# A change to a kernel

A Trainium2 kernel in raw Bass. Each change is traced through the code before it is run; then its result is given, and at the end why.

## The inputs

From the reference program:

~~~python
kernel_name = 'mk_prb_d1_jaxref_r4_85c1eb'
~~~

The reference program's inputs, by name, type and shape:

~~~text
L0_attn_x: float32 [4, 512, 512]
L0_attn_w_in: float32 [512, 2320]
L0_attn_conv_w: float32 [1280, 4]
L0_attn_conv_b: float32 [1280]
L0_attn_dt_bias: float32 [16]
L0_attn_A_log: float32 [16]
L0_attn_D: float32 [16]
L0_attn_norm_w: float32 [1024]
L0_attn_w_out: float32 [1024, 512]
L0_ffn_W1: float32 [2048, 512]
L0_ffn_W2: float32 [512, 2048]
L0_ffn_W3: float32 [2048, 512]
~~~

## The kernel

This version passes the check below. Parts that the changes do not touch are left out, as marked.

~~~python
import numpy as np
import concourse.bass as bass
from concourse import mybir
from contextlib import ExitStack
FP32, FP16, BF16, I32 = mybir.dt.float32, mybir.dt.float16, mybir.dt.bfloat16, mybir.dt.int32
ALU, ACT, AX = mybir.AluOpType, mybir.ActivationFunctionType, mybir.AxisListType
P = 128
NB, L, D = 4, 512, 512
KD = D // P
E, NH, HD, NS = 1024, 16, 64, 128
QE = E // P
CONV = E + 2 * NS
MC, MZ = CONV // P, E // P
TAPS = 4
NC = L // P
HF = 2048
JF = HF // P
# ... lines 18 to 20 left out
NT = MC + MZ + 2 * JF
PARTS, W2R = 5, 4
AHEAD = 3
FREE_BANK = 3
DT = 2 * E + 2 * NS
B_TILE, C_TILE = QE, QE + 1
CONV_ORDER = [B_TILE, C_TILE] + list(range(QE))
G0 = 4
# ... lines 29 to 49 stand in the diff
    "X": (3, 11, 18, 29),
    "S": (6, 12, 20, 27),
    "R": (8, 16, 24, 35),
    "E": (None, 6, 14, 22),
    "Y": (6, 14, 22, 32),
# ... lines 55 to 60 stand in the diff
def first_front():
    tokens = []
    for t in FIRST:
        head = t if t in ("G1S", "G1N") or not t[-1].isdigit() else t[:-1]
        i = 0 if head == t else int(t[-1])
        tokens.append(("C", B_TILE) if t == "B" else ("C", C_TILE) if t == "C" else (head, i))
    return tokens
def make_schedule(b):
    tiles = [(k, j) for j in range(JF) for k in "AU"] + [("G", j) for j in range(JF)]
# ... lines 70 to 74 left out
    else:
        for f in FRONT:
# ... lines 77 to 79 left out
            else:
                seq.append((f, (convs if f == "C" else gates).pop(0)))
            if seq[-1] == ("C", C_TILE):
                seq.append(("E", 0))
    steps = [(at if b else PREP_FIRST.get(kind, at), 0, (kind, b + 1)) for kind, at in PREP_AT.items() if b + 1 < NB]
# ... lines 85 to 90 left out
    for at, _, item in sorted(steps):
# ... lines 92 to 107 left out
    at = SCHEDULES[b].index(("T", 0))
# ... lines 109 to 135 left out
    for quad in range(4):
# ... lines 137 to 144 left out
        self.sem, self.per_batch, self.start = sem, per_batch, start
    def at(self, nb, i):
        assert nb * self.per_batch + self.start + i >= 0
        return nb * self.per_batch + (self.start + i + 1)
class Steps:
    def __init__(self, sem):
        self.sem, self.n = sem, 0
    def step(self, ins):
        ins.then_inc(self.sem, 1)
        self.n += 1
        return self.n
def build(nc, x, w_in, w_dt, w1, w3, w2, w_out, conv_w, conv_b, dt_bias, a_log, d_cols, norm_w, consts, out):
# ... lines 157 to 162 left out
    with ctx:
        def sb(name, shape, dt=FP32):
            return ctx.enter_context(nc.sbuf_tensor(name, shape, dt))
        def sem(name):
            return ctx.enter_context(nc.semaphore(name))
        con = sb("con", [P, 4 * P])
        ident, tri_le, tri_gt, ones = (con[:, i * P:(i + 1) * P] for i in range(4))
# ... lines 170 to 175 left out
        cw, cb = sb("cw", [P, MC, TAPS]), sb("cb", [P, MC])
# ... lines 177 to 180 left out
        row_sq = sb("row_sq", [P, 50])
        SQ_G0, SQ_G1, SQ_WO, SQ_Q, SQ_FREE, SQ_W2 = 0, 4, 9, 18, 34, 40
        nws = sb("nws", [P, QE])
        pool_mark, first = sb("pool_mark", [P, 1]), sb("first", [P, 1])
# ... lines 185 to 191 stand in the diff
            a = arena[:, used[0]:used[0] + words]
            used[0] += words
            return a if dt == FP32 else a.bitcast(dt)
        def cut(v, n):
            return v.rearrange("p (a b) -> p a b", a=n)
        def at(start, words):
            return arena[:, start:start + words]
        hid_at = used[0]
        hid_hi, hid_lo = cut(view(JF * L // 2, FP16), JF), cut(view(JF * L // 2, FP16), JF)
        XT = cut(view(MC * L), MC)
        gz = cut(view(MZ * L), MZ)
        csbc_at = used[0]
        csbc, Eb = cut(view(NH * P), NH), cut(view(NH * P), NH)
# ... lines 205 to 212 stand in the diff
        yl = cut(view(E // 2, FP16), QE)
        raw_at = used[0]
        raw = [cut(view(KD * P), KD) for _ in range(2)]
        parts = [view(KD * P, FP16) for _ in range(PARTS)]
        part_hi = [cut(v[:, 0:KD * P], KD) for v in parts]
        part_lo = [cut(v[:, KD * P:2 * KD * P], KD) for v in parts]
        tb = [view(L) for _ in range(2)]
        acc_at = used[0]
        acc = [view(L) for _ in range(2)]
        hs_at = used[0]
        hs = [view(L) for _ in range(2)]
        w2s_at = used[0]
        w2s = [cut(view(D, FP16), 2) for _ in range(W2R)]
        xraw_at = used[0]
        xraw = cut(view(NC * D), NC)
        racc_at = used[0]
        racc = cut(view(NC * D), NC)
        xr_at = used[0]
        xr = [view(D) for _ in range(2)]
# ... lines 232 to 239 left out
        TILE = KD * P
        CHUNK = 4 * TILE
# ... lines 242 to 246 left out
        sq_act = [at(a, CHUNK // 2).bitcast(BF16) for a in (xr_at, acc_at)]
# ... lines 248 to 259 left out
        def raw_load_view(quad, kind):
            if quad in (4, 7):
                return w2s_raw[:, kind]
            if quad == 6:
                return raw_pair if kind == 0 else hid_raw[:, :, 7]
            first = 5 if quad == 5 else 2 * quad
            return hid_raw[:, kind, first:first + 2]
        def front_raw(p):
            return raw[p] if p < 2 else staged[:, p - 2, :].rearrange("p (k m) -> p k m", k=KD)
        def raw_tile(p):
            if p < N_FRONT:
                return front_raw(p)
            quad, n = divmod(p - N_FRONT, 4)
            return raw_load_view(quad, n % 2)[:, n // 2].rearrange("p (k m) -> p k m", k=KD)
        ps = ctx.enter_context(nc.psum_tensor("ps", [P, 8 * L], FP32))
        def bank(i, n=1):
            return ps[:, i * L:(i + n) * L]
# ... lines 277 to 280 left out
        d_w2r = [sem(f"d_w2r{k}") for k in range(JF // 2)]
# ... lines 282 to 284 left out
        d_quad = [sem(f"d_quad{i}") for i in range(QUADS)]
# ... lines 286 to 290 left out
        sq_g0, sq_g1, sq_g1_pool, sq_g1_dve, sq_wo = (
            sem(n) for n in ("sq_g0", "sq_g1", "sq_g1_pool", "sq_g1_dve", "sq_wo"))
# ... lines 293 to 295 left out
        scale_g0, scale_g1, scale_13, scale_w2, scale_wo = (
            sem(n) for n in ("scale_g0", "scale_g1", "scale_13", "scale_w2", "scale_wo"))
        sq_quads, quad_sums, sq_w2_dve = sem("sq_quads"), sem("quad_sums"), sem("sq_w2_dve")
# ... lines 299 to 303 left out
        def signal(name, per_batch, start=0):
            signals.append(Signal(sem(name), per_batch, start))
            return signals[-1]
# ... lines 307 to 312 left out
        xt_done = signal("xt_done", MC, 1)
# ... lines 314 to 323 left out
        pe_tot = signal("pe_tot", NC)
# ... lines 325 to 343 left out
        sqr_ok = signal("sqr_ok", NC)
        mean_read = signal("mean_read", NC)
        yscl_ok = signal("yscl_ok", NC)
# ... lines 347 to 352 stand in the diff
        xh_ok = signal("xh_ok", NC)
        xl_ok = signal("xl_ok", NC)
        pe_dt = signal("pe_dt", 1)
# ... lines 356 to 359 left out
        dt_a = signal("dt_a", 1)
        pe_sums = signal("pe_sums", 1)
        pe_cst = signal("pe_cst", 1)
# ... lines 363 to 369 stand in the diff
        def weight_tile(key):
            kind, i = key
            return w1[i] if kind == "A" else w3[i]
# ... lines 373 to 376 left out
        def out_bank(c):
            return (bank(FREE_BANK), bank(FREE_BANK)) if c < NC - 1 else (bank(5), bank(5))
        block = ctx.enter_context(nc.Block())
        def quad_tile(quad, kind, n):
            return N_FRONT + 4 * quad + 2 * n + kind
        def load_raw(sp, quad, kind):
            if quad < 4:
                sp.wait_ge(w_lo.sem, w_lo.at(0, 8 * kind + 2 * quad + 3))
            elif quad == 5:
                sp.wait_ge(w_lo.sem, w_lo.at(0, quad_tile(3, kind, 0)))
            elif quad == 6:
                sp.wait_ge(w_lo.sem, w_lo.at(0, 1 if kind == 0 else quad_tile(3, 1, 1)))
            elif quad == 7:
                sp.wait_ge(w_lo.sem, w_lo.at(0, quad_tile(4, kind, 1)))
            src = (w1, w3)[kind]
            sp.dma_start(raw_load_view(quad, kind), src[2 * quad:2 * quad + 2].rearrange("n p c -> p n c")).then_inc(d_quad[quad], 16)
# ... lines 393 to 413 left out
        def _(sp):
# ... lines 415 to 419 left out
            for k, (lo, hi) in enumerate(G1_PIECES):
                sp.dma_start(staged[:, lo - 2:hi - 2, :], w_in[lo:hi].rearrange("n p c -> p n c")).then_inc(d_g1[k], 16)
# ... lines 422 to 426 left out
            for b in range(NB):
                for kind, i in SCHEDULES[b]:
# ... lines 429 to 444 left out
                    elif kind == "HL":
                        sp.wait_ge(esub_ok.sem, esub_ok.at(0, NC - 1))
                        for s in range(2):
                            sp.wait_ge(d_mid[s], 16 * (JF // 4))
# ... lines 449 to 464 left out
                    elif kind == "U" and i >= JF - W2R and b > 0:
                        if b == 1 and i == JF - W2R:
                            for s in range(W2R):
                                sp.wait_ge(d_w2st[s], 16 * (JF // W2R))
# ... lines 469 to 476 left out
        def three(out_ap, lhs, rhs, n):
            for i in range(n):
                for s, (a, c) in enumerate(((0, 0), (0, 1), (1, 0))):
                    ins = nc.tensor.matmul(out_ap, lhs(i, a), rhs(i, c), start=(i == 0 and s == 0),
# ... lines 481 to 484 left out
        def pe_transposes(pe, nb, quarters=range(NC)):
            for t in quarters:
# ... lines 487 to 494 left out
                for k in range(KD):
                    ins = nc.tensor.transpose(xt_bank(nb, t)[:, k * P:(k + 1) * P], xraw[:, t, k * P:(k + 1) * P], ident)
                ins.then_inc(pe_xt.sem, 1)
        def pe_dt_proj(pe, nb):
# ... lines 499 to 502 left out
            for t in range(NC):
                ins = three(bank(6)[:, t * NH:(t + 1) * NH], lambda k, a: xs[a][:, k, t * P:(t + 1) * P],
                            lambda k, c: ws[c][:, k, :], KD)
            ins.then_inc(pe_dt.sem, 1)
        def pe_cumsums(pe, nb):
# ... lines 508 to 510 left out
            nc.tensor.matmul(bank(7)[:, 2 * W4:3 * W4], ones, av, start=True, stop=True).then_inc(pe_sums.sem, 1)
            for t in range(NC):
                ins = nc.tensor.matmul(bank(6)[0:NH, t * P:(t + 1) * P], av[:, t * NH:(t + 1) * NH], tri_le,
                                       start=True, stop=True)
            ins.then_inc(pe_cst.sem, 1)
        def pe_norm(pe, lo, hi, done, start=True):
            nc.tensor.matmul(bank(FREE_BANK)[:, 0:hi - lo], ones, row_sq[:, lo:hi], start=start, stop=True).then_inc(done, 1)
        @block.tensor
        def _(pe):
# ... lines 520 to 532 left out
            for b in range(NB):
                def claim(key):
# ... lines 535 to 539 left out
                    elif bank_no >= 4 and b > 0:
                        pe.wait_ge(mamba_evac.sem, mamba_evac.at(b, -1))
                        if b == 1:
                            pe.wait_ge(evac.sem, evicted(0, ("H", JF - 1)))
                    return bank(bank_no)
                def project(key):
                    p = POS[b][key]
                    if b == 0 and p == 0:
                        to, terms = claim(key), ((part_hi[0], xh), (part_lo[0], xh), (part_hi[0], xl))
                        pe.wait_ge(xh_ok.sem, xh_ok.at(0, NC - 1))
                        pe.wait_ge(w_hi.sem, w_hi.at(0, 0))
                        for s, (w, v) in enumerate(terms):
# ... lines 552 to 555 left out
                            for k in range(KD):
                                ins = nc.tensor.matmul(to, w[:, k, :], v[:, k, :], start=(s == 0 and k == 0),
                                                       stop=(s == 2 and k == KD - 1))
                        ins.then_inc(tile_done.sem, 1)
# ... lines 560 to 564 left out
                    to = claim(key)
                    w = (part_hi[p % PARTS], part_lo[p % PARTS])
                    three(to, lambda k, a: w[a][:, k, :], lambda k, c: xs[c][:, k, :], KD).then_inc(tile_done.sem, 1)
                for kind, i in SCHEDULES[b]:
# ... lines 569 to 572 left out
                    elif kind == "G1N":
                        pe.wait_ge(scale_g0, 1)
                        pe.wait_ge(sq_g1, G1_ACT)
# ... lines 576 to 578 left out
                        for n in range(4):
                            nc.tensor.matmul(bank(FREE_BANK), ones16, sq_pool[0][:, n * TILE:(n + 1) * TILE], start=(n == 0),
                                             stop=False)
                        pe_norm(pe, SQ_G1, SQ_G1 + 4, norm_sums, start=False)
                    elif kind == "F":
# ... lines 584 to 589 left out
                        for n in range(2):
                            ins = nc.tensor.matmul(bank(6 + n), had_a, w2_raw[:, (2 * i + n) * D:(2 * i + n + 1) * D], start=True, stop=True)
                        ins.then_inc(f_done, 1)
                    elif kind == "QS":
                        if i == 0:
# ... lines 595 to 613 stand in the diff
                        if i == 0:
                            pe.wait_ge(scale_w2, 1)
                            pe.wait_ge(xdt_ok.sem, xdt_ok.at(0, NC - 1))
                        else:
                            pe.wait_ge(evac.sem, evicted(0, ("H", i - 1)))
# ... lines 619 to 625 stand in the diff
                        pe.wait_ge(xt_done.sem, xt_done.at(b, MC - 1))
                        if c == 0:
                            pe.wait_ge(evac.sem, evicted(b, last_in(b, 4, 5)))
# ... lines 629 to 635 left out
                        for q in range(QE):
                            ins = nc.tensor.transpose(bank(4, 2)[:, q * P:(q + 1) * P], XT[:, q, cols], ident)
                        ins.then_inc(pe_x.sem, 1)
# ... lines 639 to 641 left out
                    elif kind == "S":
                        pe.wait_ge(bs_ok.sem, bs_ok.at(b, c))
                        pe.wait_ge(gm_ok.sem, gm_ok.at(b, c))
                        if c > 0:
# ... lines 646 to 649 left out
                            for q in range(QE):
                                ins = nc.tensor.matmul(bank(6, 2)[:, q * P:(q + 1) * P], state[:, q * P:(q + 1) * P],
                                                       XT[:, C_TILE, cols], start=True, stop=True)
                            ins.then_inc(pe_off.sem, 1)
                        if c < NC - 1:
                            pe.wait_ge(xdec_ok.sem, xdec_ok.at(b, c))
                            for h in range(2):
                                ins = nc.tensor.matmul(bank(4 + h), Bs, Xdec[:, h * L:(h + 1) * L], start=True, stop=True)
                            ins.then_inc(pe_state.sem, 1)
                    elif kind == "Y":
# ... lines 660 to 662 left out
                        for h in range(NH):
                            r, q = HD * (h % 2), h // 2
                            ins = nc.tensor.matmul(bank(6, 2)[r:r + HD, q * P:(q + 1) * P], Xdt[:, h * HD:(h + 1) * HD],
                                                   Eb[:, h, :], start=True, stop=True)
                        ins.then_inc(pe_diag.sem, 1)
                    elif kind == "N":
                        pe.wait_ge(sq_ok.sem, sq_ok.at(b, c))
                        if c == 0:
                            pe.wait_ge(ffn_evac.sem, ffn_evac.at(b, FREE_BANK - NC))
                            if b == 0:
                                pe.wait_ge(scale_wo, 1)
                        else:
                            pe.wait_ge(mamba_evac.sem, mamba_evac.at(b, c - 1))
# ... lines 676 to 681 stand in the diff
                            pe.wait_ge(wo_l, QE)
                        pe.wait_ge(yl_ok.sem, yl_ok.at(b, c))
                        pe.wait_ge(mean_read.sem, mean_read.at(b, c))
                        ys = (yh, yl)
                        three(out_bank(c)[1], lambda q, a: ys[a][:, q, :], lambda q, d: wos[d][:, q, :], QE).then_inc(pe_wout.sem, 1)
                    elif kind == "G":
                        pe.wait_ge(hid_l.sem, hid_l.at(b, i))
                        if b == 0:
                            pe.wait_ge(evac.sem, evicted(0, ("H", i)))
                        else:
                            pe.wait_ge(d_w2s[i % W2R], ((b - 1) * (JF // W2R) + (i // W2R + 1)) * 16)
                        hw = (hid_hi, hid_lo)
                        for t in (0, FREE_BANK, 1, 2):
                            if i == 0 and t == FREE_BANK:
                                pe.wait_ge(mamba_evac.sem, mamba_evac.at(b, NC - 2))
                            elif i == 0:
                                pe.wait_ge(evac.sem, evicted(b, STREAMS[b][NT - 1]))
                            for s, (a, d) in enumerate(((0, 0), (0, 1), (1, 0))):
                                ins = nc.tensor.matmul(bank(t), hw[a][:, i, t * P:(t + 1) * P], w2s[i % W2R][:, d, :],
                                                       start=(i == 0 and s == 0), stop=(i == JF - 1 and s == 2),
                                                       skip_group_check=True)
                        ins.then_inc(w2_used.sem, 1)
                    elif kind == "XT":
                        pe.wait_ge(diag_read.sem, diag_read.at(b, NC - 1))
                        pe.wait_ge(mamba_evac.sem, mamba_evac.at(b, NC - 1))
# ... lines 707 to 743 left out
        def _(act):
# ... lines 745 to 754 left out
            def square(junk, w, column, done):
                nc.scalar.activation(junk, w, ACT.Square, accum_out=row_sq[:, column:column + 1]).then_inc(done, 1)
# ... lines 757 to 764 left out
            def split_hi(p):
                if p < N_FRONT:
                    act.wait_ge(scale_g0 if p < G0 else scale_g1, 1)
                else:
                    act.wait_ge(scale_13, SUMS_OF[(p - N_FRONT) // 4] + 1)
# ... lines 770 to 782 left out
            for k in range(1):
                act.wait_ge(d_g1[k], 16)
                act.wait_ge(sq_g0 if k == 0 else sq_g1, 3 if k == 0 else k)
                square(sq_act[0], staged[:, G1_PIECES[k][0] - 2:G1_PIECES[k][1] - 2, :].rearrange("p n c -> p (n c)"), SQ_G1 + k, sq_g1)
            for b in range(NB):
                def tanh_slot(key):
# ... lines 789 to 794 left out
                    if kind == "C":
                        act.wait_ge(xt_done.sem, xt_done.at(b, C_ORDER[i]))
# ... lines 797 to 799 left out
                def finish(key):
# ... lines 801 to 803 left out
                    if kind == "C":
                        n = C_ORDER[i]
                        act.wait_ge(tile_done.sem, tile_done.at(b, p))
                        act.wait_ge(xt_done.sem, xt_done.at(b, max(n - 2, -1)))
# ... lines 808 to 820 left out
                    if p > 0 and STREAMS[b][p - 1][0] == "C":
# ... lines 822 to 825 left out
                for kind, i in SCHEDULES[b]:
# ... lines 827 to 832 left out
                    elif kind == "G1S":
                        act.wait_ge(d_g1[1], 16)
                        act.wait_ge(sq_g1, 1)
# ... lines 836 to 855 stand in the diff
                        act.wait_ge(f_done, i + 1)
                        nc.scalar.activation(w2m[i % 2], bank(6, 2), ACT.Copy).then_inc(f_out_ok, 1)
                        if i % 2 == 0:
# ... lines 859 to 861 left out
                    elif kind == "H":
# ... lines 863 to 870 left out
                    elif kind == "WOQ":
# ... lines 872 to 874 left out
                        nc.scalar.activation(wo_junk, wo_raw[:, i, :], ACT.Square, scale=nw[:, i:i + 1],
                                             accum_out=row_sq[:, SQ_WO + i:SQ_WO + i + 1]).then_inc(sq_wo, 1)
                    elif kind == "WOH":
                        act.wait_ge(scale_wo, 1)
                        nc.scalar.activation(wo_hi[:, i, :], wo_raw[:, i, :], ACT.Copy, scale=nws[:, i:i + 1]).then_inc(wo_h, 1)
                    elif kind == "E":
                        if b == 0 and c == 0:
                            act.wait_ge(f_done, JF // 2)
                            act.wait_ge(sq_w2_dve, JF // 4)
                        elif b == 1 and c == 0:
                            act.wait_ge(h_done, JF)
# ... lines 886 to 889 left out
                        if c > 0:
                            act.wait_ge(t1_ok.sem, t1_ok.at(b, c - 2))
                            for r in range(2):
                                act.dma_start(ecsb[HD * r:HD * r + HD, :].rearrange("p (q l) -> p q l", q=QE),
# ... lines 894 to 900 stand in the diff
                        nc.scalar.activation(Bs, bank(6)[:, 0:P], ACT.Copy).then_inc(bs_ok.sem, 1)
                    elif kind == "X":
                        act.wait_ge(emin_ok.sem, emin_ok.at(b, c))
                        nc.scalar.activation(Eb, Eb, ACT.Exp).then_inc(eexp_ok.sem, 1)
                    elif kind == "S":
# ... lines 906 to 908 left out
                    elif kind == "Y":
                        if b == 0 and c == 0:
                            act.wait_ge(d_mid[0], 16 * (JF // 4))
                        act.wait_ge(ygate_ok.sem, ygate_ok.at(b, c))
                        nc.scalar.activation(t1, y, ACT.Square, accum_out=ssum).then_inc(sq_ok.sem, 1)
                    elif kind == "N":
                        act.wait_ge(yscl_ok.sem, yscl_ok.at(b, c))
                        act.wait_ge(pe_wout.sem, pe_wout.at(b, c - 1))
                        nc.scalar.activation(yh, y.rearrange("p (q l) -> p q l", q=QE), ACT.Copy, scale=yscl).then_inc(yh_ok.sem, 1)
# ... lines 918 to 926 left out
        def rsqrt(dve, steps, v, r, tmp, vh):
            k = steps.step(nc.vector.tensor_scalar(tmp.bitcast(I32), v.bitcast(I32), 1, None, ALU.logical_shift_right))
            steps.step(nc.vector.tensor_scalar(vh, v, -0.5, None, ALU.mult))
            dve.wait_ge(steps.sem, k)
            k = steps.step(nc.vector.tensor_scalar(r.bitcast(I32), tmp.bitcast(I32), -1, 0x5F3759DF, ALU.mult, ALU.add))
            for _ in range(3):
                dve.wait_ge(steps.sem, k)
                k = steps.step(nc.vector.tensor_tensor(tmp, r, r, ALU.mult))
                dve.wait_ge(steps.sem, k)
                k = steps.step(nc.vector.tensor_tensor(tmp, tmp, vh, ALU.mult))
                dve.wait_ge(steps.sem, k)
                k = steps.step(nc.vector.scalar_tensor_tensor(out=r, in0=tmp, scalar=1.5, in1=r, op0=ALU.add, op1=ALU.mult))
            dve.wait_ge(steps.sem, k)
# ... lines 940 to 964 left out
        def dve_dt(dve, steps, nb):
            dve.wait_ge(pe_dt.sem, pe_dt.at(nb, 0))
            nc.vector.scalar_tensor_tensor(out=heads(dr), in0=heads(bank(6)[:, 0:W4]), scalar=f_in[:, 0:1],
                                           in1=dtb[:].unsqueeze(1).to_broadcast([P, NC, NH]), op0=ALU.mult,
                                           op1=ALU.add).then_inc(dt_raw.sem, 1)
            dve.wait_ge(dt_exp.sem, dt_exp.at(nb, 0))
            nc.vector.tensor_scalar(du, de, 1.0, None, ALU.add).then_inc(dt_u.sem, 1)
# ... lines 972 to 984 left out
        def _(dve):
            steps = Steps(dve_steps)
            nc.vector.memset(row_sq[:], 2.0 ** -60).then_inc(guards, 1)
# ... lines 988 to 1001 left out
            for t in range(NC - 1):
                nc.vector.tensor_scalar(xraw[:, t, :], xraw[:, t, :], rstd[:, t:t + 1], nmr[:, t:t + 1], ALU.mult,
                                        ALU.add).then_inc(xn_dve, 1)
# ... lines 1005 to 1031 left out
            nc.vector.tensor_copy(ones16, ones).then_inc(ones16_ok, 1)
# ... lines 1033 to 1035 left out
            lo, hi = G1_PIECES[G1_DVE]
            w = staged[:, lo - 2:hi - 2, :].rearrange("p n c -> p (n c)")
            nc.vector.scalar_tensor_tensor(out=sq_pool[1][:, 0:(hi - lo) * TILE], in0=w, scalar=1.0, in1=w, op0=ALU.mult, op1=ALU.mult,
                                           accum_out=row_sq[:, SQ_G1 + 2:SQ_G1 + 3]).then_inc(sq_g1_dve, 1)
            for b in range(NB):
                def silu_conv(key):
                    n = TANH[b][key]
                    dve.wait_ge(tanh_ok.sem, tanh_ok.at(b, n))
                    nc.vector.scalar_tensor_tensor(out=XT[:, key[1], :], in0=tb[n % 2], scalar=1.0,
                                                   in1=acc[C_ORDER[key[1]] % 2], op0=ALU.add,
                                                   op1=ALU.mult).then_inc(xt_done.sem, 1)
                def finish(key):
# ... lines 1048 to 1051 left out
                    if kind == "C":
# ... lines 1053 to 1059 left out
                        for s in range(1, TAPS):
                            ins = nc.vector.scalar_tensor_tensor(out=a[:, s:L], in0=src[:, 0:L - s],
# ... lines 1062 to 1068 left out
                        ins.then_inc(evac.sem, 1)
                    elif kind == "Z":
                        dve.wait_ge(tanh_ok.sem, tanh_ok.at(b, tanh[key]))
                        nc.vector.scalar_tensor_tensor(out=gz[:, i, :], in0=tb[tanh[key] % 2], scalar=1.0, in1=src,
                                                       op0=ALU.add, op1=ALU.mult).then_inc(evac.sem, 1)
                    elif kind == "A":
                        dve.wait_ge(tanh_ok.sem, tanh_ok.at(b, tanh[key]))
                        dve.wait_ge(hid_l.sem, hid_l.at(b, max(i - 2, -1)))
                        nc.vector.scalar_tensor_tensor(out=hs[i % 2], in0=tb[tanh[key] % 2], scalar=1.0, in1=src,
                                                       op0=ALU.add, op1=ALU.mult).then_inc(evac.sem, 1)
# ... lines 1079 to 1085 left out
                for kind, i in SCHEDULES[b]:
                    c = i
                    if kind in WEIGHTS:
# ... lines 1089 to 1093 left out
                        if kind != "C" and p > 1 and STREAMS[b][p - 2][0] == "C":
                            silu_conv(STREAMS[b][p - 2])
                    elif kind == "G1S":
                        dve.wait_ge(norm_sums, 2)
                        to_scale(IN1, bank(FREE_BANK), ALU.add)
# ... lines 1099 to 1103 left out
                    elif kind == "F":
                        if i % 2 == 1:
                            dve.wait_ge(d_w2r[i], 16)
                            if i == 1:
                                dve.wait_ge(norm_sums, 2)
                            nc.vector.scalar_tensor_tensor(out=w2_junk, in0=w2_pair[i], scalar=1.0, in1=w2_pair[i], op0=ALU.mult,
                                                           op1=ALU.mult, accum_out=row_sq[:, SQ_W2 + i:SQ_W2 + i + 1]).then_inc(sq_w2_dve, 1)
# ... lines 1111 to 1120 stand in the diff
                                                ALU.mult).then_inc(scale_13, 1)
                    elif kind == "W2S":
                        quads = slice(W13, W13 + QUADS)
                        steps.step(nc.vector.tensor_reduce(out=top[:, 0:1], in_=scl[:, quads], axis=AX.X, op=ALU.min))
                        k = steps.step(nc.vector.tensor_reduce(out=top[:, 1:2], in_=inv[:, quads], axis=AX.X, op=ALU.max))
# ... lines 1126 to 1134 left out
                    elif kind == "H":
# ... lines 1136 to 1138 left out
                    elif kind == "WOS":
# ... lines 1140 to 1147 left out
                    elif kind == "T":
                        if b == 0 and c == 0:
                            dve.wait_ge(sq_w2, JF // 4)
# ... lines 1151 to 1166 left out
                    elif kind == "R":
                        if 0 < c < NC - 1:
                            dve.wait_ge(pe_state.sem, pe_state.at(b, c))
                            dve.wait_ge(sdec_ok.sem, sdec_ok.at(b, c - 1))
                            nc.vector.tensor_tensor(state, bank(4, 2), state, ALU.add).then_inc(state_ok.sem, 1)
                    elif kind == "Y":
# ... lines 1173 to 1177 left out
                        nc.vector.tensor_tensor(y, bank(6, 2), XD, ALU.add).then_inc(diag_read.sem, 1)
# ... lines 1179 to 1182 left out
                    elif kind == "Q":
                        dve.wait_ge(sq_ok.sem, sq_ok.at(b, c))
                        nc.vector.tensor_reduce(out=sqr, in_=t1.rearrange("p (q l) -> p l q", q=QE), axis=AX.X,
                                                op=ALU.add).then_inc(sqr_ok.sem, 1)
                    elif kind == "N":
                        dve.wait_ge(pe_tot.sem, pe_tot.at(b, c))
                        k = steps.step(nc.vector.tensor_copy(ytot, out_bank(c)[0][:, 0:1]))
                        dve.wait_ge(steps.sem, k)
                        k = steps.step(nc.vector.tensor_scalar(yhalf.bitcast(I32), ytot.bitcast(I32), 1, 0x3F800000,
                                                               ALU.logical_shift_right, ALU.bitwise_and))
                        dve.wait_ge(steps.sem, k)
                        nc.vector.tensor_scalar(yscl.bitcast(I32), yhalf.bitcast(I32), -1, 204 << 23, ALU.mult,
                                                ALU.add).then_inc(yscl_ok.sem, 1)
                        steps.step(nc.vector.tensor_scalar(yinv.bitcast(I32), yhalf.bitcast(I32), 1, 50 << 23, ALU.mult, ALU.add))
                    elif kind == "V":
                        y3 = y.rearrange("p (q l) -> p q l", q=QE)
                        dve.wait_ge(yh_ok.sem, yh_ok.at(b, c))
                        nc.vector.scalar_tensor_tensor(out=yl, in0=y3, scalar=yscl, in1=yh, op0=ALU.mult,
                                                       op1=ALU.subtract).then_inc(yl_ok.sem, 1)
# ... lines 1202 to 1213 stand in the diff
                            dve.wait_ge(d_out, b * (NC * 16) + 1)
                        nc.vector.scalar_tensor_tensor(out=racc[:, c, :], in0=out_bank(c)[1], scalar=row[:, 0:1], in1=xr[c % 2],
                                                       op0=ALU.mult, op1=ALU.add).then_inc(mamba_evac.sem, 1)
# ... lines 1217 to 1221 left out
                    elif kind == "DT":
                        dve_dt(dve, steps, i)
                    elif kind == "OUT":
                        dve.wait_ge(w2_used.sem, w2_used.at(b, JF - 1))
                        dve.wait_ge(mamba_evac.sem, mamba_evac.at(b, NC - 1))
                        for t in range(NC):
                            nc.vector.scalar_tensor_tensor(out=racc[:, t, :], in0=bank(t), scalar=f_w2[:, 0:1],
# ... lines 1229 to 1234 stand in the diff
                                    ALU.add).then_inc(xn_pool, 1)
            pool.wait_ge(d_g1[G1_POOL], 16)
            for n, tile in enumerate(range(*G1_PIECES[G1_POOL])):
                w = staged[:, tile - 2, :]
                nc.gpsimd.tensor_tensor(sq_pool[0][:, n * TILE:(n + 1) * TILE], w, w, ALU.mult).then_inc(sq_g1_pool, 1)
            for b in range(NB):
                for kind, i in SCHEDULES[b]:
# ... lines 1242 to 1245 left out
                    elif kind == "E":
                        pool.wait_ge(d_csbc, (b * NC + (c + 1)) * 16)
                        if b == 0 and c == 0:
                            pool.wait_ge(f_done, JF // 2)
                            pool.wait_ge(sq_w2, JF // 4)
                            pool.wait_ge(sq_w2_dve, JF // 4)
# ... lines 1252 to 1256 left out
                        nc.gpsimd.tensor_tensor(pool_mark[:], ones[:, 0:1], ones[:, 0:1], ALU.mult)
                        nc.gpsimd.tensor_scalar(Eb, Eb, 0.0, -3.0e38, ALU.min, ALU.max).then_inc(emin_ok.sem, 1)
                    elif kind == "T":
                        pool.wait_ge(xt_done.sem, xt_done.at(b, MC - 1))
                        if b == 0 and c == 0:
                            pool.wait_ge(d_mid[1], 16 * (JF // 4))
                        pool.wait_ge(diag_read.sem, diag_read.at(b, c - 1))
                        nc.gpsimd.tensor_tensor(XD.rearrange("p (q l) -> p q l", q=QE), XT[:, 0:QE, c * P:(c + 1) * P],
                                                dcol[:].unsqueeze(2).to_broadcast([P, QE, P]), ALU.mult).then_inc(xd_ok.sem, 1)
                        if c < NC - 1:
                            pool.wait_ge(xdt_ok.sem, xdt_ok.at(b, c))
# ... lines 1268 to 1273 stand in the diff
                        nc.gpsimd.tensor_tensor(XD, XD, t1, ALU.add).then_inc(t2_ok.sem, 1)
                        if c < NC - 1:
                            nc.gpsimd.tensor_tensor(state.rearrange("p (h d) -> p h d", h=NH), state.rearrange("p (h d) -> p h d", h=NH),
                                                    tot[:, c * NH:(c + 1) * NH].unsqueeze(2).to_broadcast([P, NH, HD]),
                                                    ALU.mult).then_inc(sdec_ok.sem, 1)
def constants():
# ... lines 1280 to 1282 left out
    return np.concatenate([np.eye(P), k[:, None] <= k[None, :], k[:, None] > k[None, :],
                           np.ones((P, P)), signs, sixteen], axis=1).astype(np.float32)
def kernel(L0_attn_x, L0_attn_w_in, L0_attn_conv_w, L0_attn_conv_b, L0_attn_dt_bias, L0_attn_A_log, L0_attn_D,
# ... lines 1286 to 1292 left out
    in_columns = [E + i * P if kind == "C" else i * P for kind, i in STREAMS[0][:N_FRONT]]
# ... lines 1294 to 1319 left out
~~~

## The check

Each version is built for the chip and then run in the instruction-level simulator with its race detector on. The run must end, and the outputs must be finite and agree with the reference within bounds. A version can fail by a data race, a semaphore race, a deadlock, NaN or inf, wrong values, a read of memory that it has not written, or a refusal by the build. The simulator fills memory that was never written with NaN and refuses most reads of bytes that still belong to an earlier tile. The race detector takes semaphore waits and drains, with what follows from them, as order. Queue order serves between TensorE's matmuls and transposes, except in the row-tile case below; on another engine it does not order a compute instruction's write after an earlier compute instruction's read, whatever the distance. It also counts as data races, when nothing orders them, two engines on one PSUM bank and 32-partition quadrant, reads included; two matmuls from different row tiles of one tiling mode into one bank and quadrant; and two Pool instructions in which different Q7 cores both read or both write the same 16 partitions, the cores being counted from each operand's start partition. A wait on an engine's compute instruction covers its earlier compute instructions. Most reads of SBUF or PSUM bytes last written under another tensor's name are refused, padding included.

## Change 1, to the kernel above

~~~diff
--- before.py
+++ after.py
@@ -29,21 +29,23 @@
 N_FRONT = MC + MZ
 G1_PIECES = ((4, 8), (8, 12), (12, 16), (16, 18))
 QUADS = 2 * JF // 4
-QUAD_SUMS = ((0,), (1,), (2, 3, 4), (5, 6), (7,))
-QUAD_SQUARES = ((0,), (1,), (2, 3, 4), (5,), (6,), (7,))
+QUAD_SUMS = ((0,), (1,), (2,), (3, 4), (5,), (6,), (7,))
+QUADS_EARLY = 4
 SUMS_OF = {q: n for n, quads in enumerate(QUAD_SUMS) for q in quads}
 G1_ACT, G1_POOL, G1_DVE = 2, 2, 3
 WARM = (32, 8)
-FIRST = ("B G1S C C0 G1N C1 Z0 DT C2 Z1 C3 Z2 SUM F0 C4 F1 Z3 F2 C5 F3 Z4 SQ0 F4 C6 F5 WOL Z5 QS0 F6 C7 SQ1 F7 Z6 E0 Z7 QS1 SQ2 A0").split()
+FIRST = ("B G1S C C0 G1N C1 Z0 DT C2 Z1 C3 Z2 SUM C4 Z3 F0 C5 F1 Z4 SQ0 F2 C6 F3 Z5 F4 QS0 C7 F5 SQ1 Z6 F6 Z7 F7 QS1 E0 A0").split()
 SPLITS = {0: ()}
 FRONT = "CZCCZCZCZCZCPCZCZCPZ"
-FIRST_AT = ([("WOQ", q, q // 2 + 1) for q in range(8)] + [("WOS", 0, 6)] +
-            [("WOH", q, at) for q, at in enumerate((7, 7, 8, 8, 9, 10, 11, 12))] +
-            [("QS", 2, 2), ("SQ", 3, 13), ("SQ", 4, 15), ("QS", 3, 16), ("SQ", 5, 19), ("QS", 4, 23)] +
-            [("XL", 0, 15), ("HL", 0, 28), ("W2S", 0, 26)] +
-            [("H", j, 30 + j) for j in range(JF)])
-STEP_FIRST = {"T": (3, 11, 19, 28), "X": (4, 14, 22, 31), "S": (6, 14, 22, 32), "R": (8, 17, 25, 35), "E": (None, 8, 16, 24),
-              "Y": (8, 16, 24, 34), "N": (10, 18, 26, 36), "Q": (10, 18, 26, 36), "V": (12, 20, 28, 38), "W": (14, 22, 30, 40)}
+FIRST_AT = ([("WOL", 0, 1)] + [("WOQ", q, q // 2 + 4) for q in range(8)] + [("WOS", 0, 9)] +
+            [("WOH", q, at) for q, at in enumerate((10, 10, 11, 11, 12, 13, 14, 15))] +
+            [("SQ", 2, 1), ("QS", 2, 3), ("SQ", 3, 4), ("SQ", 4, 5), ("QS", 3, 7), ("SQ", 5, 12), ("QS", 4, 13), ("SQ", 6, 15),
+             ("QS", 5, 18), ("SQ", 7, 19), ("QS", 6, 20)] +
+            [("XL", 0, 17), ("HL", 0, 28), ("W2S", 0, 25)] +
+            [("H", j, at) for j, at in enumerate((30, 31, 32, 33, 34, 35, 35, 38, 39, 40, 41, 42, 43, 44, 45, 46))])
+STEP_FIRST = {"T": (4, 12, 20, 29), "X": (6, 15, 23, 32), "S": (7, 15, 23, 33), "R": (9, 18, 26, 35), "E": (None, 10, 18, 26),
+              "Y": (9, 17, 25, 34), "N": (12, 19, 27, 36), "Q": (12, 19, 27, 36), "V": (14, 21, 29, 38), "W": (16, 23, 30, 40),
+              "ROW": (15, 22, 30, 39)}
 PREP_FIRST = {"LN": 35, "XT": 42, "DT": 43, "SUM": 48}
 STEP_AT = {
     "T": (3, 7, 17, 26),
@@ -55,6 +57,7 @@
     "N": (8, 16, 24, 34),
     "Q": (8, 16, 24, 34),
     "V": (10, 18, 26, 36),
+    "ROW": (11, 19, 27, 37),
     "W": (12, 20, 28, 38),
 }
 PREP_AT = {"LN": 35, "XT": 40, "DT": 41, "SUM": 48}
@@ -185,7 +188,7 @@
         f_in, f_half0, f_half, f_out, f_w2 = (sb(n, [P, 1]) for n in ("f_in", "f_half0", "f_half", "f_out", "f_w2"))
         f_13, f_had = sb("f_13", [P, QUADS]), sb("f_had", [P, QUADS])
         top = sb("top", [P, 2])
-        arena_words = 45669
+        arena_words = 45670
         arena = sb("arena", [P, arena_words])
         used = [0]
         def view(words, dt=FP32):
@@ -205,8 +208,8 @@
         Xdt_at = used[0]
         Xdt, Xdec, ecsb, state, t1, XD, y = (view(E) for _ in range(7))
         Bs, Gm = view(P), view(P)
-        sqr, small = view(P), view(8)
-        ssum, ytot, yhalf, yscl, yinv, nv, nr, ntmp = (small[:, i:i + 1] for i in range(8))
+        sqr, small = view(P), view(9)
+        ssum, ytot, yhalf, yscl, yinv, nv, nr, ntmp, nmh = (small[:, i:i + 1] for i in range(9))
         row = view(1)
         yh = cut(view(E // 2, FP16), QE)
         yl_at = used[0]
@@ -347,6 +350,8 @@
         yh_ok = signal("yh_ok", NC)
         yl_ok = signal("yl_ok", NC)
         mamba_evac = signal("mamba_evac", NC, 1)
+        guess_ok = signal("guess_ok", NC)
+        root_ok = signal("root_ok", NC)
         ln_ok = signal("ln_ok", 1)
         xn_ok = signal("xn_ok", NC)
         pe_xt = signal("pe_xt", NC)
@@ -363,7 +368,7 @@
         sums_ok = signal("sums_ok", 1)
         cst_ok = signal("cst_ok", 1)
         ecst_ok = signal("ecst_ok", 1)
-        dve_steps, act_steps = sem("dve_steps"), sem("act_steps")
+        dve_steps, act_steps, pool_steps = sem("dve_steps"), sem("act_steps"), sem("pool_steps")
         N_PAR = 6
         def evicted(b, key):
             return evac.at(0, EVICTION[b, key])
@@ -595,19 +600,19 @@
                             pe.wait_ge(scale_g1, 1)
                         else:
                             pe.wait_ge(scale_13, i)
-                        if i == 2:
+                        if i == 3:
                             pe.wait_ge(sq_w2, JF // 4)
                             pe.wait_ge(sq_w2_dve, JF // 4)
-                        elif i == 3:
+                        elif i in (4, 6):
+                            pe.wait_ge(yscl_ok.sem, yscl_ok.at(0, (i - 4) // 2))
+                        elif i == 5:
                             pe.wait_ge(mamba_evac.sem, mamba_evac.at(0, 0))
-                        elif i == 4:
-                            pe.wait_ge(mamba_evac.sem, mamba_evac.at(0, 1))
                         pe.wait_ge(sq_quads, 2 * (QUAD_SUMS[i][-1] + 1))
                         lo, n = QUAD_SUMS[i][0], len(QUAD_SUMS[i])
                         to = bank(FREE_BANK)
-                        nc.tensor.matmul(to[:, 0:2 * n], ones, row_sq[:, SQ_Q + 2 * lo:SQ_Q + 2 * (lo + n)], start=True, stop=False)
-                        ins = nc.tensor.matmul(to[:, 0:2 * n], ones, row_sq[:, SQ_FREE:SQ_FREE + 2 * n], start=False, stop=True)
-                        if i == 2:
+                        nc.tensor.matmul(to[:, 2:2 + 2 * n], ones, row_sq[:, SQ_Q + 2 * lo:SQ_Q + 2 * (lo + n)], start=True, stop=False)
+                        ins = nc.tensor.matmul(to[:, 2:2 + 2 * n], ones, row_sq[:, SQ_FREE:SQ_FREE + 2 * n], start=False, stop=True)
+                        if i == 3:
                             ins = nc.tensor.matmul(to[:, 8:17], ones, row_sq[:, SQ_W2:SQ_W2 + 9], start=True, stop=True)
                         ins.then_inc(quad_sums, 1)
                     elif kind == "H":
@@ -619,7 +624,7 @@
                         pe.wait_ge(d_h[i % W2R], 16 * (i // W2R + 1))
                         nc.tensor.matmul(bank(4), had_b, h_raw[i % W2R], start=True, stop=True).then_inc(h_done, 1)
                     elif kind == "WOS":
-                        pe.wait_ge(scale_13, 3)
+                        pe.wait_ge(scale_13, 4)
                         pe.wait_ge(sq_wo, QE)
                         pe_norm(pe, SQ_WO, SQ_WO + 9, norm_sums)
                     elif kind == "T":
@@ -676,6 +681,8 @@
                         nc.tensor.matmul(out_bank(c)[0][:, 0:1], ones, ssum, start=True, stop=True).then_inc(pe_tot.sem, 1)
                     elif kind == "V":
                         pe.wait_ge(sqr_ok.sem, sqr_ok.at(b, c))
+                        if b == 0 and c < 2:
+                            pe.wait_ge(scale_13, 5 + 2 * c)
                         nc.tensor.matmul(out_bank(c)[0][:, 1:2], sqr, cmean[:], start=True, stop=True).then_inc(pe_mean.sem, 1)
                     elif kind == "W":
                         if b == 0 and c == 0:
@@ -836,20 +843,19 @@
                         lo, hi = G1_PIECES[1]
                         square(sq_act[0], staged[:, lo - 2:hi - 2, :].rearrange("p n c -> p (n c)"), SQ_G1 + 1, sq_g1)
                     elif kind == "SQ":
-                        for quad in QUAD_SQUARES[i]:
-                            act.wait_ge(d_quad[quad], 32)
-                            if quad == 0:
-                                act.wait_ge(sq_g1, G1_ACT)
-                            elif quad == 5:
-                                act.wait_ge(xt_done.sem, xt_done.at(0, MC - 1))
-                            junk = sq_act[quad >= 5]
-                            for half_of in range(2):
-                                if quad not in (0, 5):
-                                    act.wait_ge(sq_quads, 2 * quad + half_of - 1)
-                                column = SQ_Q + 2 * quad + half_of
-                                nc.scalar.activation(junk[:, half_of * 2 * TILE:(half_of + 1) * 2 * TILE].rearrange("p (s c) -> p s c", s=2),
-                                                     raw_load_view(quad, half_of), ACT.Square,
-                                                     accum_out=row_sq[:, column:column + 1]).then_inc(sq_quads, 1)
+                        act.wait_ge(d_quad[i], 32)
+                        if i == 0:
+                            act.wait_ge(sq_g1, G1_ACT)
+                        elif i == QUADS_EARLY:
+                            act.wait_ge(xt_done.sem, xt_done.at(0, MC - 1))
+                        junk = sq_act[i >= QUADS_EARLY]
+                        for half_of in range(2):
+                            if i not in (0, QUADS_EARLY):
+                                act.wait_ge(sq_quads, 2 * i + half_of - 1)
+                            column = SQ_Q + 2 * i + half_of
+                            nc.scalar.activation(junk[:, half_of * 2 * TILE:(half_of + 1) * 2 * TILE].rearrange("p (s c) -> p s c", s=2),
+                                                 raw_load_view(i, half_of), ACT.Square,
+                                                 accum_out=row_sq[:, column:column + 1]).then_inc(sq_quads, 1)
                     elif kind == "F":
                         if i >= 2:
                             act.wait_ge(d_mid[i % 2], 16 * (i // 2))
@@ -894,7 +900,7 @@
                                               ecs_rows[b, c].rearrange("(q r) l -> r q l", r=2)[r].partition_broadcast(HD)).then_inc(d_ecsb, 16)
                     elif kind == "T":
                         if b == 0 and c == 0:
-                            act.wait_ge(sq_quads, 10)
+                            act.wait_ge(sq_quads, 2 * QUADS_EARLY)
                         act.wait_ge(mamba_evac.sem, mamba_evac.at(b, max(c - 2, -1)))
                         act.dma_start(xr[c % 2], x[b, c * P:(c + 1) * P, :]).then_inc(d_xr[c % 2], 16)
                         act.wait_ge(pe_b.sem, pe_b.at(b, c))
@@ -1111,10 +1117,10 @@
                     elif kind == "QS":
                         dve.wait_ge(quad_sums, i + 1)
                         lo, n = W13 + QUAD_SUMS[i][0], len(QUAD_SUMS[i])
-                        if i == 2:
+                        if i == 3:
                             to_scale(W2, bank(FREE_BANK)[:, 8:17], ALU.add)
                         k = steps.step(nc.vector.tensor_reduce(out=total[:, lo:lo + n], axis=AX.X, op=ALU.max,
-                                                               in_=bank(FREE_BANK)[:, 0:2 * n].rearrange("p (q k) -> p q k", k=2)))
+                                                               in_=bank(FREE_BANK)[:, 2:2 + 2 * n].rearrange("p (q k) -> p q k", k=2)))
                         dve.wait_ge(steps.sem, k)
                         scale_of(lo, n, total[:, lo:lo + n])
                         nc.vector.tensor_scalar(f_13[:, lo - W13:lo - W13 + n], inv[:, lo:lo + n], 0.5 / XS, None,
@@ -1202,12 +1208,17 @@
                         dve.wait_ge(pe_mean.sem, pe_mean.at(b, c))
                         nc.vector.tensor_scalar(nv, out_bank(c)[0][:, 1:2], EPS, None, ALU.add).then_inc(mean_read.sem, 1)
                         dve.wait_ge(mean_read.sem, mean_read.at(b, c))
-                        rsqrt(dve, steps, nv, nr, ntmp, yhalf)
-                        k = steps.step(nc.vector.tensor_scalar(row, nr, yinv, f_out[:, 0:1], ALU.mult, ALU.mult))
+                        k = steps.step(nc.vector.tensor_scalar(ntmp.bitcast(I32), nv.bitcast(I32), 1, None, ALU.logical_shift_right))
+                        steps.step(nc.vector.tensor_scalar(nmh, nv, -0.5, None, ALU.mult))
+                        dve.wait_ge(steps.sem, k)
+                        nc.vector.tensor_scalar(nr.bitcast(I32), ntmp.bitcast(I32), -1, 0x5F3759DF, ALU.mult,
+                                                ALU.add).then_inc(guess_ok.sem, 1)
                     elif kind == "W":
                         dve.wait_ge(d_xr[c % 2], (b * (NC // 2) + (c // 2 + 1)) * 16)
                         k = steps.step(nc.vector.tensor_scalar(xr[c % 2], xr[c % 2], rp1_cur[:, c:c + 1], nmr_cur[:, c:c + 1],
                                                                ALU.mult, ALU.add))
+                        dve.wait_ge(root_ok.sem, root_ok.at(b, c))
+                        k = steps.step(nc.vector.tensor_scalar(row, nr, yinv, f_out[:, 0:1], ALU.mult, ALU.mult))
                         dve.wait_ge(steps.sem, k)
                         dve.wait_ge(pe_wout.sem, pe_wout.at(b, c))
                         if c == 0:
@@ -1229,6 +1240,7 @@
                                                            in1=racc[:, t, :], op0=ALU.mult, op1=ALU.add).then_inc(ffn_evac.sem, 1)
         @block.gpsimd
         def _(pool):
+            newton = Steps(pool_steps)
             nc.gpsimd.memset(XT[:, MC - 1, 0:L // 2], 0.0).then_inc(warm_ok, 1)
             pool.wait_ge(ln_ok.sem, ln_ok.at(0, 0))
             nc.gpsimd.tensor_scalar(xraw[:, NC - 1, :], xraw[:, NC - 1, :], rstd[:, NC - 1:NC], nmr[:, NC - 1:NC], ALU.mult,
@@ -1268,6 +1280,20 @@
                             nc.gpsimd.tensor_tensor(Xdec.rearrange("p (h d) -> p h d", h=NH), Xdt.rearrange("p (h d) -> p h d", h=NH),
                                                     dec[:, c * NH:(c + 1) * NH].unsqueeze(2).to_broadcast([P, NH, HD]),
                                                     ALU.mult).then_inc(xdec_ok.sem, 1)
+                    elif kind == "ROW":
+                        pool.wait_ge(guess_ok.sem, guess_ok.at(b, c))
+                        for n in range(3):
+                            k = newton.step(nc.gpsimd.tensor_tensor(ntmp, nr, nr, ALU.mult))
+                            pool.wait_ge(newton.sem, k)
+                            k = newton.step(nc.gpsimd.tensor_tensor(ntmp, ntmp, nmh, ALU.mult))
+                            pool.wait_ge(newton.sem, k)
+                            k = newton.step(nc.gpsimd.tensor_scalar(ntmp, ntmp, 1.5, None, ALU.add))
+                            pool.wait_ge(newton.sem, k)
+                            ins = nc.gpsimd.tensor_tensor(nr, ntmp, nr, ALU.mult)
+                            if n < 2:
+                                k = newton.step(ins)
+                                pool.wait_ge(newton.sem, k)
+                        ins.then_inc(root_ok.sem, 1)
                     elif kind == "S" and c > 0:
                         pool.wait_ge(t1_ok.sem, t1_ok.at(b, c - 1))
                         pool.wait_ge(xd_ok.sem, xd_ok.at(b, c))
~~~

### Trace

1. The diff in order.
 - Constants: `QUAD_SUMS` becomes seven groups; `QUADS_EARLY = 4`; `FIRST`, `FIRST_AT`, `STEP_FIRST` and `STEP_AT` get new positions and a `ROW` step.
 - Space: `arena_words` 45670, `small` 9 words, new column `nmh`.
 - Semaphores: `guess_ok`, `root_ok`, `pool_steps`.
 - PE `QS`: new waits, output columns `2:2+2n` of bank 3, the W2 sums in group 3. `WOS` waits `scale_13` 4. `V` gets a wait on `scale_13` for c < 2 of batch 0.
 - ACT `SQ`: one quad per step; `T` waits `sq_quads` 8.
 - DVE `QS`: reads columns from 2. `V` stops at the first guess, and `W` computes `row`.
 - Pool: new `ROW` with three Newton rounds.

2. Quad counts. `QUADS` is 2*16/4 = 8, and the groups (0)(1)(2)(3,4)(5)(6)(7) cover 0..7. `SUMS_OF` gives quad 2→2, quads 3 and 4→3, quad 7→6, so `split_hi` waits for 3, 4 and 7. Tile 30 of quad 3 needs `scale_13` 4, and QS 3 stands at 7. Tile 46 of quad 7 needs 7, and QS 6 stands at 20, before the split three tiles ahead. These counts agree.

3. Squares against sums. QS 2 at 3 needs `sq_quads` 6 from SQ 2 at 1. QS 3 at 7 needs 10 from SQ 4 at 5. QS 4 at 13 needs 12 from SQ 5 at 12. QS 5 at 18 needs 14 from SQ 6 at 15. QS 6 at 20 needs 16 from SQ 7 at 19. No cycle appears.

4. Does the junk buffer collide? `sq_act[0]` is at `xr_at`, 1024 words, exactly the two `xr`. ACT `T` at c = 0 waits `sq_quads` 8, meaning quads 0..3, which are the users of that buffer. Quad 4 now goes to `acc_at` after `xt_done.at(0, MC - 1)`, so the last reader of `acc` has completed. SQ 3 and T 0 both stand at 4. `sorted(steps)` puts "SQ" before "T" when the middle keys are equal; the lines building that key are left out. No fault is shown here.

5. DVE `V`. `nv` is written and `mean_read` waited. The shift writes `ntmp` at step k, `nmh` follows, and the guess waits k, writes `nr` and increments `guess_ok`. Can Pool see an unwritten `nmh`? The guess is later on DVE than the `nmh` write, and a wait on an instruction covers earlier ones. Each name has a DVE write before Pool's first read.

6. Pool `ROW`. Each round is `ntmp = nr*nr`, `ntmp *= nmh`, `ntmp += 1.5`, `nr = ntmp*nr`, each separated by `newton` waits. The last increments `root_ok` instead of `newton`. With n = 0, 1, 2 that is 4+4+3 steps and one `root_ok`, four per batch, as `signal("root_ok", NC)` expects. The Trainium skill's page on GPSIMD says consecutive Pool instructions are no barrier between cores; here every operand starts at partition 0, and each dependence has a wait. The operands are SBUF fp32 `[P,1]`, legal for Pool.

7. Reuse between chunks. V(c+1) overwrites `ntmp`, `nmh`, `nr`. DVE `W` of c waits `root_ok` and then the `row` step before V(c+1): W at 16, 23, 30 against V at 21, 29, 38; in the later table W at 12, 20, 28 against V at 18, 26, 36. `yinv` from N is covered by the step wait in V before `W` reads it, and the next N (19, 27, 36) follows W. `row` is rewritten after N has waited `pe_tot`, which follows PE's wait on `mamba_evac` of c-1. The row path closes.

8. Space. `small` grows one word and so does the arena; the remaining views shift by four bytes and stay aligned for fp16 and fp32. Growth is small.

9. Bank 3 before chunk 0. QS 3's read ends with `scale_13` 4; `WOS` waits that, and N(0) waits `scale_wo`. QS 4 at 13 falls between N(0) at 12 and V(0) at 14. PE waits `yscl_ok.at(0, 0)`, so DVE has read column 0. V(0) waits `scale_13` 5, the increment after DVE's read of QS 4. Ordered both ways.

10. QS 6 at 20 falls between N(1) at 19 and V(1) at 21. It waits `yscl_ok.at(0, 1)`, and V(1) waits 5+2 = 7. Ordered.

11. QS 5 at 18 falls between W(0) at 16 and N(1) at 19. PE waits `mamba_evac.at(0, 0)`, writes bank 3 columns 2:4 and increments `quad_sums`. DVE then runs `tensor_reduce` over `bank(FREE_BANK)[:, 2:2 + 2 * n]`. The next PE write to bank 3 is N(1): `out_bank(1)[0][:, 0:1]`. Its waits are `sq_ok.at(0, 1)` and `mamba_evac.at(0, 0)`. Does either follow DVE's read of QS 5?

12. `mamba_evac.at(0, 0)` was met before QS 5's matmul, so it says nothing. `sq_ok` comes from ACT's square in Y(1), after `ygate_ok`, fed from the Y step; Y(1) now stands at 17, before QS 5 on DVE. In the old tables QS 3 stood at 16 with Y(1) at 16, and "QS" sorts before "Y" given equal middle keys, so `sq_ok` covered that old read. The new positions take that order away, and no wait for `scale_13` 6 stands in N.

13. Could PE work between 18 and 19 cover it? A tile needs its weight splits, prepared up to three tiles earlier, and an earlier tile's eviction; both look to be ahead of QS 5 on DVE, though the claim lines are partly left out. Q(1), which follows QS 5 on DVE, feeds only V(1), after N(1). The printed lines show no order.

14. Different columns do not help. The Trainium skill's PSUM page states that TensorE writing and VectorE reading one bank and quadrant collide even at disjoint columns, and the check counts that as a data race.

15. Weighing: the Newton handoff, counts and buffers close on explicit waits. The open place is DVE's QS 5 read of bank 3 against PE's N(1) write. The unseen claim and schedule lines leave some room for a pass; the forecast is a data race by PSUM bank conflict.

Verdict before the run: it fails with a data race (chance of passing: 35 in 100).

### Result

The version failed with a data race.

~~~text
PsumBankConflict: PSUM bank conflict (core 0): DVE READ(ps) and the earlier PE WRITE(ps) both use PSUM bank 3, partitions 0-31, and nothing orders them: the earlier instruction is PE instruction #682 and engine DVE is only synchronized with PE instructions through #669.
Prior Instruction I-1574 :  PE Matmult wait:S[mamba_evac]>=2 out=[dt.float32@ps_set+1536:[[4096, 128], [1, 1]]] in=[dt.float32@arena_set+29056:[[45670, 128], [1, 1]], dt.float32@con_set+384:[[512, 128], [1, 128]]] start_tensor_calc=True stop_tensor_calc=True tile_size=(128, 128) tile_position=(0, 0)  update:S[pe_tot]++1
Current Instruction I-8059 : DVE TensorReduce wait:S[quad_sums]>=6 out=[dt.float32@total_set+10:[[12, 128], [1, 1]]] in=[dt.float32@ps_set+1538:[[4096, 128], [2, 1], [1, 2]]] op=AluOpType.max axis=AxisListType.X  update:S[dve_steps]++1
~~~

## Trying a fix

Steps 11 and 12 found this. The PE write waiting `mamba_evac` 2 is N(1), on column 0 (`ps` offset 1536). The DVE reduce waiting `quad_sums` 6 is QS 5, at offset 1538. N(1) lacks a wait for `scale_13` 6.

~~~diff
--- before.py
+++ after.py
@@ -679,4 +679,6 @@
                         else:
                             pe.wait_ge(mamba_evac.sem, mamba_evac.at(b, c - 1))
+                        if b == 0 and c == 1:
+                            pe.wait_ge(scale_13, 6)
                         nc.tensor.matmul(out_bank(c)[0][:, 0:1], ones, ssum, start=True, stop=True).then_inc(pe_tot.sem, 1)
                     elif kind == "V":
~~~

DVE's sixth `scale_13` increment follows the QS 5 reduce, so N(1) now writes bank 3 after that read. QS 5 at 18 precedes N at 19 and its DVE work needs nothing from N(1), so no cycle arises. V(0) and V(1) already carry their own waits, and no count or space changes. The remaining risk is a later fault in the moved schedule that this one hid; a pass is more likely. Chance of passing: 77 in 100.

The patched version passed the check.

The pass confirms that the added order closes the race and that no deadlock or second failure follows in the simulator; the patched version was not run on a chip. It cures the fault: N(1) now waits for the increment after the sum read. Only the unsafe overlap of N(1)'s write with that read goes. The quad groups and the Pool rounds stay. That QS 5 needs nothing from N(1) rests partly on left-out schedule lines.

## Why change 1 failed

The rule is that a wait orders a later write after a read only if the increment it counts comes with the read or is ordered after it. A `mamba_evac` count that QS 5 itself had already waited for cannot do so, and disjoint columns do not help, since the check counts bank and quadrant.

Before the change, QS 3 and Y(1) both stood at 16; "QS" sorts first if the unseen middle keys are equal. The Y(1) to `sq_ok` chain, partly in left-out lines, then likely protected N(1). Now Y(1) stands at 17 and QS 5 at 18, so the `sq_ok` count that N(1) waits for comes from a step ahead of that read.

On a chip harm is possible: the Trainium skill's PSUM page says that a TensorE write overlapping a VectorE read of one bank and quadrant raises `PSUM_COLLISION`, even at disjoint columns, and mostly corrupts the read. Whether the two would meet in time was not run.

The trace in hindsight. The forecast of the trace was right, and steps 11 and 12 decided it.

Step 13 left open whether unseen PE work orders the two; the message, "nothing orders them", settles it. Step 11's claim that N(1) is the next PE write to the bank leaned on partly unseen claim lines. Steps 4 and 12 assumed equal middle sort keys, step 12 also the unseen `ygate_ok` increment, and step 2 the unseen place of the split. Step 4 was wrong to give quads 0..3 as the users of `sq_act[0]`: the two G1 squares on ACT write it too, but quad 0 waits for them through `sq_g1`, so its conclusion stands. The patched version passed, so the check found no second fault behind this one.

To carry over. When a schedule table moves steps that share a PSUM bank, check that each later TensorE write is ordered after the other engine's last access to the same bank and 32-partition quadrant, even at other columns. The order may come from a wait at the write, from one before it in the queue, or through a chain of waits. A count that the matmul feeding that read had already waited for does not order the read.
